# A change to a kernel

A Trainium2 kernel in raw Bass. Each change is traced through the code before it is run; then its result is given, and at the end why.

## The inputs

From the reference program:

~~~python
kernel_name = 'mk_flamingo_gated_d1_seqx_r8_75d11d'
~~~

The reference program's inputs, by name, type and shape:

~~~text
x: float32 [4, 512, 128]
ctx_1024: float32 [4, 77, 128]
mask_BxS2_bk0: bool [4, 77]
g_xattn: float32 [1]
g_ffn: float32 [1]
L0_xattn_W_Q: float32 [128, 128]
L0_xattn_b_Q: float32 [128]
L0_xattn_W_K: float32 [128, 128]
L0_xattn_b_K: float32 [128]
L0_xattn_W_V: float32 [128, 128]
L0_xattn_b_V: float32 [128]
L0_xattn_W_O: float32 [128, 128]
L0_xattn_b_O: float32 [128]
L0_ffn_Wr: float32 [128, 8]
L0_ffn_Wg: float32 [8, 128, 64]
L0_ffn_Wu: float32 [8, 128, 64]
L0_ffn_Wd: float32 [8, 64, 128]
L0_ffn_Sg: float32 [128, 128]
L0_ffn_Su: float32 [128, 128]
L0_ffn_Sd: float32 [128, 128]
L0_ffn_expert_bias: float32 [8]
~~~

## The kernel

This version passes the check below. Parts that the changes do not touch are left out, as marked.

~~~python
from contextlib import ExitStack
import concourse.bass as bass
from concourse import mybir
F32 = mybir.dt.float32
F32R = mybir.dt.float32r
U8 = mybir.dt.uint8
ALU = mybir.AluOpType
ACT = mybir.ActivationFunctionType
AX = mybir.AxisListType
P = 128
B = 4
S = 512
D = 128
NT = S // P
H = 16
DH = D // H
LK = 77
G = 4
HG = H // G
GR = HG * DH
TERMS = 3
KR = TERMS * GR
MR = 2 * H
GK = HG * LK
HALF = 2 * GK
NC = 5
CH = 2 * NC
GS = 436
E = 8
# ... lines 30 to 33 left out
EPS = 1e-5
QB = 3
PR = 4
HR = 4
# ... lines 38 to 44 stand in the diff
def kx_parts(half, c):
    parts = []
    if P * c < GK:
        parts.append((2 * half, 2 * half * GS + P * c))
    if P * c + chunk_rows(c) > GK:
        parts.append((2 * half + 1, 2 * half * GS + P + P * c))
# ... lines 51 to 83 stand in the diff
        order += [("mx", b, n) for b, n in max_due(step)]
        for stage in ("mt", "k"):
            order += [(stage, b) for b in due(stage, step)]
        order += [("vr", b, i) for b, i in repeats_due(step)]
# ... lines 88 to 93 stand in the diff
def build(nc, x, ctx, mask, mask_t, g_att, g_ffn, w_q, b_q, b_qx, w_k, b_k, w_v, b_v, w_o, b_o,
          w_r, w_g, w_u, w_d, s_g, s_u, s_d, e_bias, out):
    with ExitStack() as stack:
        def sb(name, shape, dt=F32):
            return stack.enter_context(nc.sbuf_tensor(name, shape, dt))
        def ps(name):
            return stack.enter_context(nc.psum_tensor(name, [P, 512], F32))
        def sem(name):
            return stack.enter_context(nc.semaphore(name))
# ... lines 103 to 106 left out
        WQ = sb("WQ", [D, D]); WK = sb("WK", [D, D]); WV = sb("WV", [D, D]); WO = sb("WO", [D, D])
        BQ = sb("BQ", [D, 1]); BV = sb("BV", [D, 1]); BO = sb("BO", [P, D])
        BK = sb("BK", [KR, G]); BQX = sb("BQX", [KR, G])
        GATES = sb("GATES", [P, 2]); TG = sb("TG", [P, 2])
        WR = sb("WR", [D, E]); EB = sb("EB", [P, E])
# ... lines 112 to 118 stand in the diff
        BVB = sb("BVB", [D, P])
        BIAS = sb("BIAS", [P, D])
        SEL = sb("SEL", [LK, 3, LK])
        VER = sb("VER", [P, NC, B])
        BD = sb("BD", [P, NC, H // 2, DH])
        MK = sb("MK", [KR, HG])
# ... lines 125 to 136 left out
        ST1 = sb("ST1", [P, B, NT, 6]); MV1 = sb("MV1", [P, B, NT, 2])
        VE1 = sb("VE1", [P, B, NT]); RS1 = sb("RS1", [P, B, NT])
        XN = sb("XN", [P, 2, NT, D]); XNT = sb("XNT", [D, 2, S])
        QH = sb("QH", [D, 2, S], F32R); QL = sb("QL", [D, 2, S], F32R)
        QX = sb("QX", [KR + MR, QB, G, S], F32R)
        KF = sb("KF", [KR, 2, G, LK]); KS = sb("KS", [KR, 2, G, LK], F32R)
        KX = sb("KX", [KR + MR, QB, G * GS], F32R)
# ... lines 144 to 150 stand in the diff
        ST2 = sb("ST2", [P, B, NT, 6]); MV2 = sb("MV2", [P, B, NT, 2])
        VE2 = sb("VE2", [P, B, NT]); RS2 = sb("RS2", [P, B, NT])
        XN2 = sb("XN2", [P, NT, D])
        X2H = sb("X2H", [D, B, S], F32R); X2L = sb("X2L", [D, B, S], F32R)
        WQX = PROB[:, 0, 0:TERMS * D].rearrange("p (g j r) -> p g j r", g=G, j=TERMS)
# ... lines 156 to 160 left out
        RA = sb("RA", [P, B, NT, E]); RB = sb("RB", [P, B, NT, E]); RW = sb("RW", [P, B, NT, E])
        RHL = sb("RHL", [P, B, NT, RR], F32R)
# ... lines 163 to 182 stand in the diff
        dve = sem("dve")
        prep = sem("prep")
        var1_ready = sem("var1_ready"); xn_ready = sem("xn_ready"); ql_ready = sem("ql_ready")
        ct_ready = sem("ct_ready"); cv_ready = sem("cv_ready"); ks_ready = sem("ks_ready"); ver_ready = sem("ver_ready"); den_ready = sem("den_ready")
        mhl_ready = sem("mhl_ready")
        bias_ready = sem("bias_ready")
        drained = sem("drained")
        at_ready = sem("at_ready"); x1_ready = sem("x1_ready"); var2_ready = sem("var2_ready")
        xn2_ready = sem("xn2_ready"); x2l_ready = sem("x2l_ready"); lg_ready = sem("lg_ready")
        dm_ready = sem("dm_ready"); rhl_ready = sem("rhl_ready")
# ... lines 193 to 199 stand in the diff
        filled = sem("filled")
        t1_done = sem("t1_done"); q_done = sem("q_done"); bo_done = sem("bo_done")
        s_done = sem("s_done"); pv_done = sem("pv_done");
        o_done = sem("o_done"); t2_done = sem("t2_done"); lg_done = sem("lg_done");
        gate_done = sem("gate_done"); rw_done = sem("rw_done"); y_chunk = sem("y_chunk"); y_done = sem("y_done")
        last_hidden = sem("last_hidden")
        PREP_MK, PREP_MI, PREP_TILE, PREP_SELE0, PREP_SEL, PREP_SELE, PREP_RV, PREP_AI, PREP_WO, PREP_BVB = range(1, 11)
        CT_READY = [1, 2, 3, 3]
        CONST_ID, CONST_RHL, CONST_PAD, CONST_BD, CONST_RANK = 1, 2, 3, 5, 6
        Q0_BANK = [sring[0], sring[1], acc[0], acc[1]]
# ... lines 210 to 217 left out
        def _(sp):
# ... lines 219 to 222 left out
            sp.dma_start(WV[:], w_v).then_inc(d_wv, 16)
            sp.dma_start(BQ[:], col(b_q)).then_inc(d_bq1, 16)
            sp.dma_start(X[:, 2], tok(x, 2)).then_inc(d_x[2], 16)
            sp.dma_start(X[:, 3], tok(x, 3)).then_inc(d_x[3], 16)
            sp.dma_start(GATES[:, 0:1], on_all(g_att, P)).then_inc(d_gate, 16)
            sp.dma_start(GATES[:, 1:2], on_all(g_ffn, P)).then_inc(d_gate, 16)
            def send_q(b):
                if b >= QB:
                    sp.wait_ge(s_done, CH * (b - QB + 1))
                sp.wait_ge(qh_ready, b)
                for term, src in enumerate((QH, QH, QL)):
                    if src is QL:
                        sp.wait_ge(ql_ready, b)
                    for g in range(G):
# ... lines 237 to 249 stand in the diff
            sp.dma_start(WGU[:, 1, EC * P:], s_u).then_inc(d_ffn, 16)
            sp.dma_start(WD[:, 0:EC, :], w_d.rearrange("(c e) f d -> (e f) c d", c=EC)).then_inc(d_ffn, 16)
            sp.dma_start(WD[:, EC, :], s_d).then_inc(d_ffn, 16)
            sp.dma_start(WR[:], w_r).then_inc(d_ffn, 16)
            sp.dma_start(WO[:], w_o).then_inc(d_att, 16)
            sp.dma_start(BV[:], col(b_v)).then_inc(d_att, 16)
            sp.dma_start(BO[:], on_all(b_o, P)).then_inc(d_att, 16)
            sp.dma_start(EB[:], on_all(e_bias, P)).then_inc(d_att, 16)
            send_q(1)
# ... lines 259 to 266 stand in the diff
            for half in range(2):
                tiles = slice(NT // 2 * half, NT // 2 * (half + 1))
                sp.wait_ge(out_ready, B + half)
                sp.dma_start(tok(out, B - 1)[:, tiles], OUT[:, (B - 1) % 2, tiles]).then_inc(d_out[B - 1], 16)
            for b in range(B):
                sp.wait_ge(d_out[b], 32 if b == B - 1 else 16)
        @block.gpsimd
        def _(pool):
            steps = [0]
            def step(ins):
                steps[0] += 1
                ins.then_inc(pool_step, 1)
                pool.wait_ge(pool_step, steps[0])
            step(pool.memset(ID[:], 0.0))
            pool.affine_select(out=ID[:], in_=ID[:], compare_op=ALU.not_equal, fill=1.0, base=0,
# ... lines 282 to 295 stand in the diff
                step(pool.tensor_scalar(AI[:, b, 0], ID[0:LK, 0:LK], VC[:, b:b + 1], None, ALU.mult))
                step(pool.tensor_scalar(SPREAD[:, b], INV[:, b], RV[:, b:b + 1], None, ALU.mult))
                pool.tensor_tensor(AI[:, b, 0], AI[:, b, 0], SPREAD[:, b], ALU.add).then_inc(mix_ready, 1)
# ... lines 299 to 303 left out
            pool.affine_select(out=BD[:], in_=BD[:], compare_op=ALU.is_ge, fill=0.0, base=LK - 1,
                               pattern=[[-P, NC], [LK, H // 2], [0, DH]], channel_multiplier=-1).then_inc(const_ready, 2)
            for e in range(E):
                last = pool.memset(RANK[:, e:e + 1], float(E - e))
# ... lines 308 to 315 stand in the diff
                pool.tensor_tensor(XR[:, b], X[:, b], BIAS[:].unsqueeze(1).to_broadcast([P, NT, D]), ALU.add).then_inc(xb_ready, 1)
            def denominators(b):
                if b == 0:
                    pool.wait_ge(ver_ready, 1)
                if b >= QB:
                    pool.wait_ge(pv_done, CH * (b - QB + 1))
                pool.tensor_tensor(VBD[:, b % QB].rearrange("p c a (t n) -> p c (a t) n", t=2)[:, :, 1:3], BD[:].rearrange("p c h d -> p c (h d)").unsqueeze(2).to_broadcast([P, NC, 2, D // 2]),
                                   VER[:, :, b:b + 1].unsqueeze(3).to_broadcast([P, NC, 2, D // 2]), ALU.mult).then_inc(den_ready, 1)
            def ffn_weights(part):
                pool.wait_ge(s_done, FFN_WEIGHTS[part])
# ... lines 326 to 329 left out
                elif part == 1:
                    pool.wait_ge(wffn_ready, 2)
                    pool.tensor_tensor(WRX[:, 1], WR[:], WRX[:, 0].bitcast(F32), ALU.subtract).then_inc(wffn_ready, 1)
                    pool.tensor_tensor(WGUL[:], WGU[:], WGUH[:].bitcast(F32), ALU.subtract).then_inc(wffn_ready, 1)
# ... lines 334 to 359 stand in the diff
                for b in due("pick", now):
                    pool.wait_ge(dm_ready, b + 1)
                    pool.tensor_tensor(EX[:, b], EULER[:], DM[:, b], ALU.pow).then_inc(ex_ready, 1)
        @block.scalar
        def _(act):
            nc.scalar.preload_act_table_set("natural_log_exp_and_others")
            act.dma_start(MASK8[:], mask.rearrange("(o b) k -> o b k", o=1).to_broadcast([LK, B, LK])).then_inc(d_mask, 16)
            act.dma_start(MASKT[:], mask_t).then_inc(d_mask, 16)
            act.dma_start(CTX[:], ctx.rearrange("b k d -> k b d")).then_inc(d_ctx, 16)
            act.dma_start(WQ[:], w_q).then_inc(d_wq, 16)
            act.dma_start(WK[:], w_k).then_inc(d_wk, 16)
            for term in range(TERMS):
# ... lines 372 to 377 stand in the diff
            repeated(WKX[:], WK).then_inc(wqx_ready, 1)
            def xnt(b):
                act.wait_ge(t1_done, b + 1)
                if b == 2:
# ... lines 382 to 393 stand in the diff
            def context(pair):
                act.wait_ge(ct_done, pair + 2)
                pairs = slice(2 * pair, 2 * pair + 2)
                both = post[:, 0:4 * LK].rearrange("p (b a k) -> p b a k", b=2, a=2)
                act.activation(CTV[:, pairs].rearrange("p b (r k) -> p b r k", r=3),
                               both[:, :, 1].unsqueeze(2).to_broadcast([D, 2, 3, LK]), ACT.Copy).then_inc(cv_ready, 1)
                if pair == 0:
                    act.activation(CTK[:, 1], both[:, 1, 0], ACT.Copy).then_inc(ct_ready, 1)
                else:
                    act.activation(CTK[:, pairs], both[:, :, 0], ACT.Copy).then_inc(ct_ready, 1)
                    act.activation(VER[:].rearrange("p c b -> p (c b)"), post[:, 4 * LK:4 * LK + NC * B], ACT.Copy).then_inc(ver_ready, 1)
            def first_queries(g):
                act.wait_ge(q0_done, g + 1)
                act.activation(QX[0:KR, 0, g], Q0_BANK[g][0:KR, :], ACT.Identity, bias=BQX[:, g:g + 1]).then_inc(q0h_ready, 1)
            def indicator(s):
                act.activation(KX[KR:KR + MR, s].rearrange("p (g c) -> p g c", g=G)[:, :, 0:GK]
                               .rearrange("p g (h k) -> p g h k", h=HG),
                               MI[KR:KR + MR, :].rearrange("p (g h) -> p g h", g=G).unsqueeze(3).to_broadcast([MR, G, HG, LK]),
                               ACT.Copy).then_inc(ind_ready, 1)
            def kx(b, heads=range(HG)):
                act.wait_ge(ks_ready, b + 1)
                if b >= QB:
                    act.wait_ge(s_done, CH * (b - QB + 1))
                for h in heads:
                    act.activation(KX[0:KR, b % QB].rearrange("p (g c) -> p g c", g=G)[:, :, LK * h:LK * h + LK],
                                   KS[:, b % 2].bitcast(F32), ACT.Copy, scale=MK[:, h:h + 1]).then_inc(kx_ready, 1)
            def exp(n):
                rows = chunk_rows(n % NC)
                act.wait_ge(s_done, n + 1)
                if n >= PR:
                    act.wait_ge(pv_done, n - PR + 1)
                act.activation(PROB[0:rows, n % PR], sring[n % 2][0:rows, :], ACT.Exp, scale=DH ** -0.5).then_inc(exp_ready, 1)
            def inverse(b, half):
                n = 2 * b + half
                num, den = (slice(0, 64), slice(64, P)) if half == 0 else (slice(64, P), slice(0, 64))
                act.wait_ge(pv_done, NC * (n + 1))
                act.activation(LD[num], acc[n % 2][den, :], ACT.Ln).then_inc(ln_ready, 1)
                act.wait_ge(ln_ready, n + 1)
                if n >= 2:
                    act.wait_ge(at_ready, n - 1)
                act.activation(RD[num], LD[num], ACT.Exp, scale=-1.0).then_inc(rd_ready, 1)
# ... lines 435 to 444 stand in the diff
            first_queries(3)
# ... lines 446 to 466 stand in the diff
                    act.wait_ge(drained, DRAIN[("up", n - 2)] + 1)
                act.activation(SL[:, n % 2], sring[n % 2][:], ACT.Silu).then_inc(silu_ready, 1)
            for now in range(CHUNKS + FFN):
                if now < CHUNKS:
                    exp(now)
                else:
                    silu(now - CHUNKS)
# ... lines 474 to 485 stand in the diff
                for b in due("x2h", now):
                    x2h(b)
        @block.vector
        def _(v):
            steps = [0]
            def step(ins):
                steps[0] += 1
                ins.then_inc(dve, 1)
                v.wait_ge(dve, steps[0])
# ... lines 495 to 507 left out
            def ln1_stats(b):
                v.wait_ge(d_x[b], 16)
                stats(X, ST1, MV1, b, var1_ready)
            def ln1_apply(b):
                v.wait_ge(rs1_ready, b + 1)
                if b >= 2:
                    v.wait_ge(t1_done, b - 1)
                for t in range(NT):
                    v.tensor_scalar(XN[:, b % 2, t], X[:, b, t], MV1[:, b, t, 0:1], RS1[:, b, t:t + 1],
                                    ALU.subtract, ALU.mult).then_inc(xn_ready, 1)
            def ql(b):
                v.wait_ge(q_done, b)
# ... lines 520 to 526 stand in the diff
                v.scalar_tensor_tensor(QX[lo, 0, g], Q0_BANK[g][lo, :], BQX[lo, g:g + 1], QX[lo, 0, g].bitcast(F32),
# ... lines 528 to 534 stand in the diff
                                BK[:].unsqueeze(2).to_broadcast([KR, G, LK]), ALU.add).then_inc(drained, 1)
                v.wait_ge(drained, DRAIN[("k", b)] + 1)
                if b >= 2:
                    v.wait_ge(kx_ready, HG * (b - 1))
                step(v.tensor_copy(KS[:, b % 2], KF[:, b % 2]))
                lo = slice(GR, 2 * GR)
                v.tensor_tensor(KS[lo, b % 2], KF[lo, b % 2], KS[lo, b % 2].bitcast(F32), ALU.subtract).then_inc(ks_ready, 1)
            def keys_vr(b, i):
                bank = full(("vr", b, i))
                first, last = 4 * i, min(4 * i + 4, NC)
                if i == 0 and b >= QB:
                    v.wait_ge(pv_done, CH * (b - QB + 1))
                v.tensor_tensor(VBD[:, b % QB, first:last].rearrange("p c a (t n) -> p c (a t) n", t=2)[:, :, 0:4:3],
                                bank[:, 0:(last - first) * D].rearrange("p (c a n) -> p c a n", a=2, n=D // 2),
                                BD[:, first:last].rearrange("p c h d -> p c (h d)").unsqueeze(2).to_broadcast([P, last - first, 2, D // 2]),
                                ALU.mult).then_inc(drained, 1)
            def maximum(b, n):
                bank = full(("mx", b, n))
                t, j = max_unit(b, n)
                h0, h1 = MAXJ[j]
                v.tensor_reduce(MX[:, b, t, h0:h1], bank[:, 0:(h1 - h0) * LK].rearrange("p (h k) -> p h k", k=LK), AX.X, ALU.max).then_inc(drained, 1)
            def split_max(b):
                v.wait_ge(drained, DRAIN[("mx", b, 3 * NT - 1)] + 1)
                mx = MX[:, b].rearrange("p t (g r) -> p (t g) r", g=G)
                hl = MHL[:, b].rearrange("p t g m r -> p (t g) m r")
                step(v.tensor_scalar(hl[:, :, 0, :], mx, -1.0, None, ALU.mult))
# ... lines 561 to 573 stand in the diff
            def routing_rows(b):
                v.tensor_tensor(RWT[:, b].rearrange("p (t n) -> p t n", t=NT), full(("rt", b))[:, 0:P].unsqueeze(1).to_broadcast([P, NT, P]),
                                TILE[:].unsqueeze(2).to_broadcast([P, NT, P]), ALU.mult).then_inc(drained, 1)
            def normalise(b, half):
# ... lines 578 to 582 left out
                v.tensor_tensor(AT[num], acc[n % 2][num, :], RD[num], ALU.mult).then_inc(at_ready, 1)
            def last_normalise(part):
                n = 2 * B - 1
                num, den, toks = slice(64, P), slice(0, 64), slice(S // 2 * part, S // 2 * (part + 1))
# ... lines 587 to 595 left out
            def residual(b):
# ... lines 597 to 608 left out
            def x2l(b):
# ... lines 610 to 615 left out
            def pick(b, k, logits):
# ... lines 617 to 624 left out
            def first_pick(b):
# ... lines 626 to 645 left out
            def finish_rows(b):
# ... lines 647 to 649 left out
                bank = y_bank[b % 2]
                v.tensor_tensor(OUT[:, b % 2].rearrange("p t d -> p (t d)"), bank[:], XR[:, b].rearrange("p t d -> p (t d)"), ALU.add).then_inc(out_ready, 1)
            def first_keys(h):
                v.wait_ge(ks_ready, 1)
                v.tensor_scalar(KX[0:KR, 0].rearrange("p (g c) -> p g c", g=G)[:, :, LK * h:LK * h + LK],
                                KS[:, 0].bitcast(F32), MK[:, h:h + 1], None, ALU.mult).then_inc(kx_ready, 1)
            v.wait_ge(const_ready, CONST_ID)
            v.tensor_reduce(MK[:], ID[0:KR, 0:KR].rearrange("p (j h d) -> p h j d", j=TERMS, h=HG), AX.XY, ALU.add).then_inc(prep, 1)
            v.tensor_reduce(MI[KR:KR + MR].rearrange("p (g h) -> p g h", g=G), ID[KR:KR + MR, KR:KR + MR].rearrange("p (g j h) -> p g h j", g=G, j=2), AX.X, ALU.add).then_inc(prep, 1)
            v.tensor_reduce(TILE[:], ID[:].rearrange("p (t r) -> p t r", t=NT), AX.X, ALU.add).then_inc(prep, 1)
            v.tensor_reduce(SELE0[:], ID[:].rearrange("p (t j e) -> p e t j", t=NT, j=4)[:, :, :, 0:2], AX.XY, ALU.add).then_inc(prep, 1)
            v.tensor_copy(SEL[:], ID[0:LK, 0:LK].unsqueeze(1).to_broadcast([LK, 3, LK])).then_inc(prep, 1)
            v.wait_ge(prep, PREP_SELE0)
            v.tensor_copy(SELE[:], SELE0[:].unsqueeze(2).to_broadcast([P, E, FE])).then_inc(prep, 1)
            ln1_stats(0)
            v.wait_ge(d_mask, 32)
# ... lines 666 to 700 stand in the diff
                bank = full(("up", n))
                if n < HR:
# ... lines 703 to 708 left out
                if n == FFN - 1:
                    for at in (slice(0, S // 2), slice(S // 2, S)):
                        v.tensor_tensor(HID[:, n % HR, at], SL[:, n % 2, at], bank[:, at], ALU.mult).then_inc(last_hidden, 1)
                elif c == FC - 1:
                    v.tensor_tensor(HID[:, n % HR], SL[:, n % 2], bank[:], ALU.mult).then_inc(drained, 1)
# ... lines 714 to 769 left out
            for half in range(2):
                v.wait_ge(y_done, B + half)
                tiles = slice(NT // 2 * half, NT // 2 * (half + 1))
                v.tensor_tensor(OUT[:, (B - 1) % 2, tiles], (y_bank[(B - 1) % 2], post)[half][:].rearrange("p (t d) -> p t d", t=NT)[:, tiles],
                                XR[:, B - 1, tiles], ALU.add).then_inc(out_ready, 1)
        @block.tensor
# ... lines 776 to 800 stand in the diff
                pe.matmul(post[:, 0:LK], CTX[:, 0], AI[:, 0, 0], start=True, stop=True).then_inc(ct_done, 1)
            def context(pair):
# ... lines 803 to 805 left out
                for b in (2 * pair, 2 * pair + 1):
                    at = 2 * LK * (b - 2 * pair)
                    last = pe.matmul(post[:, at:at + 2 * LK], CTX[:, b], AI[:, b].rearrange("p a k -> p (a k)"), start=True, stop=True)
                if pair == 1:
                    for c in range(NC):
                        at = P * c % LK
                        last = pe.matmul(post[:, 4 * LK + B * c:4 * LK + B * c + B], SEL[:].rearrange("p a k -> p (a k)")[:, at:at + P], VE[:],
# ... lines 813 to 816 left out
            def keys_k(b):
                bank = drained_bank(("k", b))
                pe.wait_ge(ct_ready, CT_READY[b])
                for g in range(G):
                    last = pe.matmul(bank[0:KR, LK * g:LK * g + LK], WKX[:, g].rearrange("p a r -> p (a r)"), CTK[:, b],
                                     start=True, stop=True)
                last.then_inc(filled, 1)
            def keys_vr(b, i):
                bank = drained_bank(("vr", b, i))
                pe.wait_ge(cv_ready, b // 2 + 1)
                for c in range(4 * i, min(4 * i + 4, NC)):
                    at = P * c % LK
                    last = pe.matmul(bank[:, D * (c - 4 * i):D * (c - 4 * i + 1)], CTV[:, b, at:at + P], WV[:], start=True, stop=True)
                last.then_inc(filled, 1)
            def maximum(b, n):
                bank = drained_bank(("mx", b, n))
# ... lines 833 to 835 left out
                while h < h1:
                    g, end = h // HG, min(h1, (h // HG + 1) * HG)
                    at = GS * g + LK * (h - HG * g)
# ... lines 839 to 842 left out
            def max_rows(b):
                bank = drained_bank(("mt", b))
                pe.wait_ge(mhl_ready, b + 1)
                pe.transpose(bank[:, 0:P], MHL[:, b].rearrange("p t g m r -> p (t g m r)").bitcast(F32), ID[:]).then_inc(filled, 1)
# ... lines 847 to 857 left out
            def weigh(n):
                b, i = n // CH, n % CH
# ... lines 860 to 863 left out
                if i == 0:
                    pe.wait_ge(den_ready, b + 1)
                    pe.wait_ge(drained, DRAIN[("vr", b, 0)] + 1)
                if i == NC - 1:
                    pe.wait_ge(drained, DRAIN[("vr", b, 1)] + 1)
                pe.wait_ge(exp_ready, n + 1)
                last = pe.matmul(acc[(2 * b + half) % 2][:], VBD[0:rows, b % QB, c, half], PROB[0:rows, n % PR],
                                 start=(c == 0), stop=(c == NC - 1))
# ... lines 872 to 877 stand in the diff
                last.then_inc(o_done, 1)
            def t2(b):
                pe.wait_ge(xn2_ready, NT * (b + 1))
                for t in range(NT):
                    last = pe.transpose(post[:, P * t:P * t + P], XN2[:, t], ID[:])
                last.then_inc(t2_done, 1)
            def logits(b):
# ... lines 885 to 887 left out
                for t in range(NT):
                    toks = slice(P * t, P * t + P)
                    at = 2 * E * t
# ... lines 891 to 893 left out
            def routing_rows(b):
                pe.wait_ge(rhl_ready, b + 1)
                bank = drained_bank(("rt", b))
                pe.transpose(bank[:, 0:P], RHL[:, b].rearrange("p t r -> p (t r)").bitcast(F32), ID[:]).then_inc(filled, 1)
            def split_product(bank, w, c, b, done):
                at = slice(P * c, P * c + P)
# ... lines 900 to 902 left out
            def gate_up(n):
# ... lines 904 to 910 left out
                if c < EC:
# ... lines 912 to 916 left out
                    pe.wait_ge(drained, DRAIN[("rt", b)] + 1)
                    pe.matmul(rw_bank[:], SELE[:, 2 * c:2 * c + 2].rearrange("p e f -> p (e f)"), RWT[:, b], start=True, stop=True).then_inc(rw_done, 1)
            def down(n):
                b, k = n // FC, n % FC
                b, c = ffn_chunk(n)
                bank = y_bank[b % 2]
                if n < FFN - 1:
# ... lines 924 to 929 stand in the diff
                    pe.wait_ge(lg_ready, B)
                first, final = ((0,), (NT - 1,)) if b < B - 1 else ((0, NT // 2), (NT // 2 - 1, NT - 1))
                if k == 0 and b >= 2:
                    pe.wait_ge(out_ready, b - 1)
                for t in range(NT):
                    if n == FFN - 1 and t % (NT // 2) == 0:
                        pe.wait_ge(last_hidden, t // (NT // 2) + 1)
                    if b == B - 1 and t == NT // 2:
                        bank = post
                    last = pe.matmul(bank[:, D * t:D * t + D], HID[:, n % HR, P * t:P * t + P], WDG[:, c],
# ... lines 940 to 942 left out
                last.then_inc(y_done if k == FC - 1 else y_chunk, 1)
            pe.wait_ge(const_ready, CONST_ID)
# ... lines 945 to 951 stand in the diff
            keys_k(0)
            for g in range(1, G):
                first_queries(g)
            pe.wait_ge(mix_ready, 1)
            context(0)
            pe.wait_ge(kx_ready, HG)
            for n in range(3 * NT):
# ... lines 959 to 989 stand in the diff
                        pe.wait_ge(wffn_ready, 4)
                    gate_up(now - CHUNKS)
                for b, n in max_due(now):
                    if n == 0:
                        pe.wait_ge(kx_ready, HG * (b + 1))
                        pe.wait_ge(d_q[b], 16 * TERMS * G)
                    maximum(b, n)
                for b in due("t1", now):
                    t1(b)
                for b in due("q", now):
                    q(b)
                for _ in due("bo", now):
# ... lines 1002 to 1047 left out
~~~

## The check

Each version is built for the chip and then run in the instruction-level simulator with its race detector on. The run must end, and the outputs must be finite and agree with the reference within bounds. A version can fail by a data race, a semaphore race, a deadlock, NaN or inf, wrong values, a read of memory that it has not written, or a refusal by the build. The simulator fills memory that was never written with NaN and refuses most reads of bytes that still belong to an earlier tile. The race detector takes semaphore waits and drains, with what follows from them, as order. Queue order serves between TensorE's matmuls and transposes, except in the row-tile case below; on another engine it does not order a compute instruction's write after an earlier compute instruction's read, whatever the distance. It also counts as data races, when nothing orders them, two engines on one PSUM bank and 32-partition quadrant, reads included; two matmuls from different row tiles of one tiling mode into one bank and quadrant; and two Pool instructions in which different Q7 cores both read or both write the same 16 partitions, the cores being counted from each operand's start partition. A wait on an engine's compute instruction covers its earlier compute instructions. Most reads of SBUF or PSUM bytes last written under another tensor's name are refused, padding included.

## Change 1, to the kernel above

~~~diff
--- before.py
+++ after.py
@@ -38,7 +38,7 @@
 LAG = 2
 CHUNKS = CH * B
 FFN = FC * B
-MAX_RUN = {1: [2, 2, 2, 2, 2, 2], 2: [2, 2, 2, 2, 2, 1, 1], 3: [2, 2, 2, 2, 2, 1, 1]}
+MAX_RUN = [2, 2, 2, 2, 2, 1, 1]
 MAXJ = [(0, 6), (6, 12), (12, 16)]
 def chunk_rows(c):
     return min(P, HALF - P * c)
@@ -51,33 +51,31 @@
     return parts
 STEP = {
     "ln1_stats": [None, None, 0, 6], "ln1_apply": [None, None, 1, 8],
-    "t1": [None, None, 2, 12], "xnt": [None, None, 1, 12], "q": [None, None, 3, 14],
-    "qh": [None, None, 2, 12], "ql": [None, None, 4, 14],
-    "k": [None, None, 4, 14], "kx": [None, 0, 4, 14], "vr": [0, 5, 8, 16], "den": [None, 3, 9, 16],
-    "mx": [None, 2, 9, 20], "split_max": [None, 7, 16, 26], "mt": [None, 8, 17, 27],
+    "t1": [None, None, 3, 11], "xnt": [None, None, 2, 11], "q": [None, None, 4, 13],
+    "qh": [None, None, 3, 12], "ql": [None, None, 5, 13],
+    "k": [None, None, 4, 14], "kx": [None, None, 4, 14], "vr": [1, 5, 8, 16], "den": [None, None, None, 16],
+    "mx": [None, 0, 9, 20], "split_max": [None, 6, 16, 26], "mt": [None, 7, 17, 27],
     "inverse0": [9, 16, 25, 37], "normalise0": [10, 18, 27, 39], "inverse1": [12, 22, 31, None], "normalise1": [14, 24, 33, None],
     "last_normalise": [41, 42],
-    "project": [15, 24, 34, 47], "residual": [15, 25, 35, 47], "ln2": [17, 27, 36, 48], "t2": [19, 29, 39, 50],
-    "x2h": [18, 28, 38, 50], "x2l": [19, 29, 39, 50], "logits": [20, 30, 41, 51], "sum": [20, 31, 41, 50], "first_pick": [21, 32, 44, 50], "pick": [23, 33, 45, 51],
+    "project": [15, 24, 34, 47], "residual": [15, 25, 35, 47], "ln2": [17, 27, 36, 48], "t2": [18, 28, 39, 49],
+    "x2h": [17, 27, 38, 49], "x2l": [18, 28, 39, 49], "logits": [19, 29, 41, 50], "sum": [19, 30, 41, 49], "first_pick": [20, 31, 44, 49], "pick": [22, 32, 45, 50],
     "weights": [24, 34, 46, 52], "rt": [27, 35, 48, 54],
-    "wo": [3], "bo": [4], "bias": [5],
+    "ind": [None, 6, 8], "wo": [0], "bo": [1], "bias": [1],
 }
 FFN_WEIGHTS = [11, 12, 13]
 def due(stage, step):
     return [b for b, at in enumerate(STEP[stage]) if at == step]
+K1_AT = 7
 def max_unit(b, n):
     return (n % NT, n // NT) if b == 0 else (n // len(MAXJ), n % len(MAXJ))
 def max_due(step):
-    due_now = []
-    for b in range(1, B):
-        run, at = MAX_RUN[b], step - STEP["mx"][b]
-        if 0 <= at < len(run):
-            due_now += [(b, n) for n in range(sum(run[:at]), sum(run[:at + 1]))]
-    return due_now
+    return [(b, n) for b in range(B) if STEP["mx"][b] is not None and 0 <= step - STEP["mx"][b] < len(MAX_RUN)
+            for n in range(sum(MAX_RUN[:step - STEP["mx"][b]]), sum(MAX_RUN[:step - STEP["mx"][b] + 1]))]
 def repeats_due(step):
     return [(b, i) for b in range(B) for i in range(2) if STEP["vr"][b] + i == step]
 def drain_order():
-    order = [("k", 0)] + [("mx", 0, n) for n in range(3 * NT)] + [("mt", 0), ("k", 1)]
+    order = [("k", 0)] + [("mx", 0, n) for n in range(K1_AT + 1)] + [("k", 1)]
+    order += [("mx", 0, n) for n in range(K1_AT + 1, 3 * NT)] + [("mt", 0)]
     for step in range(CHUNKS + FFN):
         if step >= CHUNKS:
             order.append(("up", step - CHUNKS))
@@ -88,6 +86,14 @@
         order += [("rt", b) for b in due("rt", step)]
     return order
 DRAIN = {use: n for n, use in enumerate(drain_order())}
+USES = drain_order()
+RING = 3
+ROWS = [2, 3, 3, 3]
+ROWS_DONE = [sum(ROWS[:b + 1]) for b in range(B)]
+def ring_bank(n):
+    return n % RING if n < DRAIN[("up", 0)] else (n - DRAIN[("up", 0)]) % 2
+def ring_before(n):
+    return max([m for m in range(n) if ring_bank(m) == ring_bank(n)], default=None)
 def ffn_chunk(n):
     b, k = n // FC, n % FC
     return b, (k - 1) % FC if b < B - 1 else k
@@ -112,7 +118,7 @@
         WGU = sb("WGU", [D, 2, FC * P])
         WD = sb("WD", [P, FC, D])
         ID = sb("ID", [P, P])
-        NEG_HALF = sb("NEG_HALF", [P, NT]); EULER = sb("EULER", [P, NT])
+        NEG_HALF = sb("NEG_HALF", [P, NT]); SMALL = sb("SMALL", [P, 1]); EULER = sb("EULER", [P, NT])
         RANK = sb("RANK", [P, E])
         WKX = sb("WKX", [D, G, TERMS, GR])
         WOG = sb("WOG", [D, D])
@@ -144,7 +150,6 @@
         VBD = sb("VBD", [P, QB, NC, 2, P])
         MX = sb("MX", [P, B, NT, H])
         MHL = sb("MHL", [P, B, NT, G, 2, HG], F32R)
-        MT = sb("MT", [P, 2, P], F32R)
         PROB = sb("PROB", [P, PR, S])
         LD = sb("LD", [P, S]); RD = sb("RD", [P, S])
         AT = sb("AT", [D, S])
@@ -163,20 +168,19 @@
         RWT = sb("RWT", [P, B, S], F32R)
         AR = sb("AR", [P, 2, S])
         SL, HID, OUT = XNT, PROB, XN
-        dring = [ps("dring0"), ps("dring1")]
+        dring = [ps(f"dring{i}") for i in range(RING)]
         sring = [ps("sring0"), ps("sring1")]
         acc = [ps("acc0"), ps("acc1")]
-        pre = ps("pre")
         post = ps("post")
-        rw_bank, y_bank = acc[0], [pre, acc[1]]
+        rw_bank, y_bank = acc[0], [dring[2], acc[1]]
+        pre = [acc[1], sring[0], post, post]
         d_x = [sem(f"d_x{b}") for b in range(B)]
         d_mask = sem("d_mask"); d_ctx = sem("d_ctx"); d_att = sem("d_att"); d_ffn = sem("d_ffn")
         d_wq = sem("d_wq"); d_wk = sem("d_wk"); d_wv = sem("d_wv"); d_gate = sem("d_gate"); d_bq = sem("d_bq"); d_bq1 = sem("d_bq1")
         d_bk = sem("d_bk")
         d_q = [sem(f"d_q{b}") for b in range(B)]
-        d_m = [sem(f"d_m{b}") for b in range(B)]
         d_out = [sem(f"d_out{b}") for b in range(B)]
-        pool_step = sem("pool_step"); mix_ready = sem("mix_ready")
+        pool_step = sem("pool_step"); mix_ready = sem("mix_ready"); ls_ready = sem("ls_ready")
         const_ready = sem("const_ready")
         xb_ready = sem("xb_ready"); rs1_ready = sem("rs1_ready"); rs2_ready = sem("rs2_ready")
         ex_ready = sem("ex_ready"); wffn_ready = sem("wffn_ready")
@@ -193,7 +197,7 @@
         ar_ready = sem("ar_ready"); out_ready = sem("out_ready")
         wqx_ready = sem("wqx_ready"); q0h_ready = sem("q0h_ready"); q0l_ready = sem("q0l_ready")
         ct_done = sem("ct_done"); q0_done = sem("q0_done")
-        tanh_ready = sem("tanh_ready"); ind_ready = sem("ind_ready"); m0_ready = sem("m0_ready")
+        tanh_ready = sem("tanh_ready"); ind_ready = sem("ind_ready"); m_ready = sem("m_ready")
         xnt_ready = sem("xnt_ready"); qh_ready = sem("qh_ready"); kx_ready = sem("kx_ready")
         exp_ready = sem("exp_ready"); ln_ready = sem("ln_ready"); rd_ready = sem("rd_ready")
         x2h_ready = sem("x2h_ready"); silu_ready = sem("silu_ready")
@@ -237,13 +241,6 @@
                         rows = slice(GR * g, GR * g + GR)
                         sp.dma_start(QX[GR * term:GR * term + GR, b % QB, g, :].bitcast(F32),
                                      src[rows, b % 2, :].bitcast(F32)).then_inc(d_q[b], 16)
-            def send_max(b):
-                if b >= QB:
-                    sp.wait_ge(s_done, CH * (b - QB + 1))
-                sp.wait_ge(drained, DRAIN[("mt", b)] + 1)
-                for t in range(NT):
-                    sp.dma_start(QX[KR:KR + MR, b % QB, :, P * t:P * t + P].bitcast(F32),
-                                 MT[MR * t:MR * t + MR, b % 2].bitcast(F32).unsqueeze(1).to_broadcast([MR, G, P])).then_inc(d_m[b], 16)
             sp.dma_start(WGU[:, 0, 0:EC * P].rearrange("d (e f) -> d e f", e=E), w_g.rearrange("e d f -> d e f")).then_inc(d_ffn, 16)
             sp.dma_start(WGU[:, 1, 0:EC * P].rearrange("d (e f) -> d e f", e=E), w_u.rearrange("e d f -> d e f")).then_inc(d_ffn, 16)
             sp.dma_start(WGU[:, 0, EC * P:], s_g).then_inc(d_ffn, 16)
@@ -259,8 +256,6 @@
             for now in range(CHUNKS):
                 for b in due("q", now):
                     send_q(b)
-                for b in due("mt", now):
-                    send_max(b)
             for b in range(B - 1):
                 sp.wait_ge(out_ready, b + 1)
                 sp.dma_start(tok(out, b), OUT[:, b % 2]).then_inc(d_out[b], 16)
@@ -282,14 +277,13 @@
                                pattern=[[-1, P]], channel_multiplier=1).then_inc(const_ready, 1)
             step(pool.memset(NEG_HALF[:], -0.5))
             step(pool.memset(EULER[:], 2.718281828459045))
+            step(pool.memset(SMALL[:], EPS))
             pool.memset(RHL[:].bitcast(F32), 0.0).then_inc(const_ready, 1)
             pad = KX[:].rearrange("p s (g c) -> p (s g) c", g=G)[:, :, GK:GS]
             pool.memset(pad.bitcast(F32), 0.0).then_inc(const_ready, 1)
             def rstd(mv, ve, rs, b, ready):
                 step(pool.tensor_scalar(ve[:, b], mv[:, b, :, 1], EPS, None, ALU.add))
                 pool.tensor_tensor(rs[:, b], ve[:, b], NEG_HALF[:], ALU.pow).then_inc(ready, 1)
-            pool.wait_ge(var1_ready, 1)
-            rstd(MV1, VE1, RS1, 0, rs1_ready)
             pool.wait_ge(prep, PREP_RV)
             step(pool.tensor_tensor(AI[:, :, 1], ID[0:LK, 0:LK].unsqueeze(1).to_broadcast([LK, B, LK]), VE[:].unsqueeze(2).to_broadcast([LK, B, LK]), ALU.mult))
             def mixing(b):
@@ -308,8 +302,6 @@
                 if e < E - 1:
                     step(last)
             last.then_inc(const_ready, 1)
-            pool.wait_ge(var1_ready, 2)
-            rstd(MV1, VE1, RS1, 1, rs1_ready)
             def residual_bias(b):
                 pool.wait_ge(d_x[b], 16)
                 pool.wait_ge(bias_ready, 1)
@@ -334,26 +326,26 @@
                 else:
                     pool.wait_ge(tanh_ready, 1)
                     pool.tensor_scalar(WDG[:], WD[:], TG[:, 1:2], None, ALU.mult).then_inc(wffn_ready, 1)
-            pool.wait_ge(const_ready, CONST_BD)
+            pool.wait_ge(const_ready, CONST_RANK)
             denominators(0)
             pool.wait_ge(var1_ready, 3)
             rstd(MV1, VE1, RS1, 2, rs1_ready)
+            pool.wait_ge(xn_ready, NT * 3)
+            denominators(1)
+            residual_bias(0)
+            residual_bias(1)
+            denominators(2)
+            pool.wait_ge(var1_ready, 4)
+            rstd(MV1, VE1, RS1, 3, rs1_ready)
             for now in range(CHUNKS + FFN):
                 for part, at in enumerate(FFN_WEIGHTS):
                     if at == now:
                         ffn_weights(part)
+                for b in due("project", now):
+                    if 1 <= b < B - 1:
+                        residual_bias(b + 1)
                 for b in due("den", now):
-                    pool.wait_ge(s_done, now)
                     denominators(b)
-                for _ in due("bias", now):
-                    residual_bias(0)
-                for b in due("ln1_stats", now):
-                    if b == 3:
-                        pool.wait_ge(var1_ready, 4)
-                        rstd(MV1, VE1, RS1, 3, rs1_ready)
-                for b in due("project", now):
-                    if b + 1 < B:
-                        residual_bias(b + 1)
                 for b in due("residual", now):
                     pool.wait_ge(var2_ready, b + 1)
                     rstd(MV2, VE2, RS2, b, rs2_ready)
@@ -372,6 +364,13 @@
                 act.dma_start(BQX[GR * term:GR * term + GR, :], b_qx).then_inc(d_bq, 16)
             def repeated(wx, w):
                 return act.activation(wx, w[:].rearrange("p (g r) -> p g r", g=G).unsqueeze(2).to_broadcast([D, G, TERMS, GR]), ACT.Copy)
+            def first_rstd(b):
+                act.wait_ge(var1_ready, b + 1)
+                act.activation(VE1[:, b], MV1[:, b, :, 1], ACT.Ln, bias=SMALL[:]).then_inc(ls_ready, 1)
+                act.wait_ge(ls_ready, b + 1)
+                act.activation(RS1[:, b], VE1[:, b], ACT.Exp, scale=-0.5).then_inc(rs1_ready, 1)
+            act.wait_ge(const_ready, CONST_RHL)
+            first_rstd(0)
             act.wait_ge(d_wq, 16)
             repeated(WQX, WQ).then_inc(wqx_ready, 1)
             act.wait_ge(d_wk, 16)
@@ -382,12 +381,12 @@
                     act.wait_ge(q0_done, G)
                 if b == 3:
                     act.wait_ge(q_done, 1)
-                act.activation(XNT[:, b % 2], pre[:], ACT.Copy).then_inc(xnt_ready, 1)
+                act.activation(XNT[:, b % 2], pre[b][:], ACT.Copy).then_inc(xnt_ready, 1)
             def qh(b):
                 act.wait_ge(q_done, b)
                 if b >= 3:
                     act.wait_ge(d_q[b - 2], 16 * TERMS * G)
-                act.activation(QH[:, b % 2], pre[:], ACT.Identity, bias=BQ[:]).then_inc(qh_ready, 1)
+                act.activation(QH[:, b % 2], pre[b][:], ACT.Identity, bias=BQ[:]).then_inc(qh_ready, 1)
             def first_context():
                 act.wait_ge(ct_done, 1)
                 act.activation(CTK[:, 0], post[:, 0:LK], ACT.Copy).then_inc(ct_ready, 1)
@@ -435,10 +434,11 @@
             def x2h(b):
                 act.wait_ge(t2_done, b + 1)
                 act.activation(X2H[:, b], post[:], ACT.Copy).then_inc(x2h_ready, 1)
+            xnt(0)
             first_context()
-            xnt(0)
             act.wait_ge(d_bq, 48)
             first_queries(0)
+            first_rstd(1)
             first_queries(1)
             kx(0, range(HG // 2))
             first_queries(2)
@@ -446,21 +446,22 @@
             context(0)
             act.wait_ge(prep, PREP_MI)
             indicator(0)
+            xnt(1)
             context(1)
-            xnt(1)
             act.wait_ge(d_bq1, 16)
             qh(1)
+            kx(1)
             act.wait_ge(d_gate, 32)
             act.activation(TG[:], GATES[:], ACT.Tanh).then_inc(tanh_ready, 1)
             nc.scalar.preload_act_table_set("natural_log_exp_and_others")
-            def first_rows(t):
-                act.wait_ge(filled, DRAIN[("mt", 0)] + 1)
-                act.activation(QX[KR:KR + MR, 0, :, P * t:P * t + P],
-                               dring[DRAIN[("mt", 0)] % 2][MR * t:MR * t + MR, 0:P].unsqueeze(1).to_broadcast([MR, G, P]), ACT.Copy).then_inc(m0_ready, 1)
-            for t in range(NT // 2):
-                first_rows(t)
-            indicator(1)
-            indicator(2)
+            def max_rows(b, t):
+                if b >= QB:
+                    act.wait_ge(s_done, CH * (b - QB + 1))
+                act.wait_ge(filled, DRAIN[("mt", b)] + 1)
+                act.activation(QX[KR:KR + MR, b % QB, :, P * t:P * t + P],
+                               dring[ring_bank(DRAIN[("mt", b)])][MR * t:MR * t + MR, 0:P].unsqueeze(1).to_broadcast([MR, G, P]), ACT.Copy).then_inc(m_ready, 1)
+            for t in range(ROWS[0]):
+                max_rows(0, t)
             def silu(n):
                 act.wait_ge(gate_done, n + 1)
                 if n >= 2:
@@ -474,12 +475,17 @@
                 for half in range(2):
                     for b in due(f"inverse{half}", now):
                         inverse(b, half)
-                if now == STEP["kx"][1]:
-                    kx(1)
+                for b in due("mt", now):
+                    max_rows(b, 0)
+                    max_rows(b, 1)
+                for b in due("mt", now - 1):
+                    max_rows(b, 2)
                 for b in due("xnt", now):
                     xnt(b)
                 for b in due("qh", now):
                     qh(b)
+                for s in due("ind", now):
+                    indicator(s)
                 for b in range(2, B):
                     if 0 <= now - STEP["kx"][b] < HG:
                         kx(b, [now - STEP["kx"][b]])
@@ -520,7 +526,7 @@
                 v.wait_ge(qh_ready, b)
                 if b >= 3:
                     v.wait_ge(d_q[b - 2], 16 * TERMS * G)
-                v.scalar_tensor_tensor(QL[:, b % 2], pre[:], BQ[:], QH[:, b % 2].bitcast(F32), ALU.add, ALU.subtract).then_inc(ql_ready, 1)
+                v.scalar_tensor_tensor(QL[:, b % 2], pre[b][:], BQ[:], QH[:, b % 2].bitcast(F32), ALU.add, ALU.subtract).then_inc(ql_ready, 1)
             def first_queries(g):
                 lo = slice(2 * GR, KR)
                 v.wait_ge(q0h_ready, g + 1)
@@ -528,7 +534,7 @@
                                        ALU.add, ALU.subtract).then_inc(q0l_ready, 1)
             def full(use):
                 v.wait_ge(filled, DRAIN[use] + 1)
-                return dring[DRAIN[use] % 2]
+                return dring[ring_bank(DRAIN[use])]
             def keys_k(b):
                 bank = full(("k", b))
                 v.tensor_tensor(KF[:, b % 2], bank[0:KR, 0:GK].rearrange("p (g k) -> p g k", g=G),
@@ -561,13 +567,10 @@
                 v.scalar_tensor_tensor(hl[:, :, 1, :], mx, -1.0, hl[:, :, 0, :].bitcast(F32), ALU.mult, ALU.subtract).then_inc(mhl_ready, 1)
             def max_rows(b):
                 bank = full(("mt", b))
-                if b == 3:
-                    v.wait_ge(d_m[1], 16 * NT)
-                v.tensor_copy(MT[:, b % 2], bank[:, 0:P]).then_inc(drained, 1)
-            def first_rows():
-                bank = full(("mt", 0))
-                for t in range(NT // 2, NT):
-                    last = v.tensor_copy(QX[KR:KR + MR, 0, :, P * t:P * t + P], bank[MR * t:MR * t + MR, 0:P].unsqueeze(1).to_broadcast([MR, G, P]))
+                if b >= QB:
+                    v.wait_ge(s_done, CH * (b - QB + 1))
+                for t in range(ROWS[b], NT):
+                    last = v.tensor_copy(QX[KR:KR + MR, b % QB, :, P * t:P * t + P], bank[MR * t:MR * t + MR, 0:P].unsqueeze(1).to_broadcast([MR, G, P]))
                     if t < NT - 1:
                         mark(last)
                 last.then_inc(drained, 1)
@@ -666,35 +669,35 @@
             mark(v.tensor_scalar(VC[:], MASKT[:], -1.0, 1.0, ALU.mult, ALU.add))
             step(v.tensor_copy(INV[:], MASK8[:]))
             step(v.tensor_reduce(NV[:], INV[:], AX.X, ALU.add))
+            ln1_apply(0)
             step(v.tensor_scalar(NV1[:], NV[:], -1.0, float(LK), ALU.mult, ALU.add))
             mark(v.tensor_scalar(ALLM[:], NV1[:], 0.0, None, ALU.is_equal))
-            ln1_apply(0)
             step(v.tensor_scalar(NV1[:], NV1[:], 1.0, None, ALU.max))
             mark(v.tensor_tensor(VE[:], VC[:], ALLM[:], ALU.add))
             step(v.reciprocal(RNV[:], NV1[:]))
             mark(v.scalar_tensor_tensor(AI[:, 0, 0], ID[0:LK, 0:LK], VC[:, 0:1], ID[0:LK, 0:LK], ALU.mult, ALU.mult))
             step(v.tensor_tensor(RV[:], RNV[:], VC[:], ALU.mult))
             v.scalar_tensor_tensor(AI[:, 0, 0], INV[:, 0], RV[:, 0:1], AI[:, 0, 0], ALU.mult, ALU.add).then_inc(prep, 2)
+            ln1_stats(1)
             v.wait_ge(d_bk, 48)
             keys_k(0)
             for h in range(HG // 2, HG):
                 first_keys(h)
             first_queries(0)
+            ln1_apply(1)
             first_queries(1)
             for n in range(3 * NT):
                 maximum(0, n)
-                if n == 0:
-                    ln1_stats(1)
                 if n == 1:
                     first_queries(2)
                 if n == 3:
-                    ln1_apply(1)
                     first_queries(3)
-                if n == 9:
+                if n == 6:
                     ql(1)
+                if n == K1_AT:
+                    keys_k(1)
             split_max(0)
-            first_rows()
-            keys_k(1)
+            max_rows(0)
             v.wait_ge(const_ready, CONST_BD)
             def hidden(n):
                 b, c = ffn_chunk(n)
@@ -776,25 +779,30 @@
         def _(pe):
             def drained_bank(use):
                 n = DRAIN[use]
-                if n >= 2:
-                    pe.wait_ge(drained, n - 1)
-                return dring[n % 2]
+                before = ring_before(n)
+                if before is not None:
+                    pe.wait_ge(drained, before + 1)
+                    if USES[before][0] == "mt":
+                        pe.wait_ge(m_ready, ROWS_DONE[USES[before][1]])
+                return dring[ring_bank(n)]
             def spin(bank, times):
                 for _ in range(times):
                     pe.matmul(bank[:, 0:P], ID[:], ID[:], start=True, stop=True)
             def t1(b):
                 if b == 1:
-                    pe.wait_ge(xnt_ready, 1)
+                    pe.wait_ge(q0l_ready, 1)
+                if b == 2:
+                    pe.wait_ge(bias_ready, 1)
                 if b >= 2:
                     pe.wait_ge(qh_ready, b - 1)
                     pe.wait_ge(ql_ready, b - 1)
                 for t in range(NT):
                     pe.wait_ge(xn_ready, NT * b + t + 1)
-                    last = pe.transpose(pre[:, P * t:P * t + P], XN[:, b % 2, t], ID[:])
+                    last = pe.transpose(pre[b][:, P * t:P * t + P], XN[:, b % 2, t], ID[:])
                 last.then_inc(t1_done, 1)
             def q(b):
                 pe.wait_ge(xnt_ready, b + 1)
-                pe.matmul(pre[:], WQ[:], XNT[:, b % 2], start=True, stop=True).then_inc(q_done, 1)
+                pe.matmul(pre[b][:], WQ[:], XNT[:, b % 2], start=True, stop=True).then_inc(q_done, 1)
             def first_context():
                 pe.wait_ge(d_ctx, 16)
                 pe.wait_ge(prep, PREP_AI)
@@ -872,6 +880,9 @@
                 last.then_inc(pv_done, 1)
             def project(b):
                 pe.wait_ge(at_ready, 2 * b + 2)
+                if b == 0:
+                    pe.wait_ge(qh_ready, B - 1)
+                    pe.wait_ge(ql_ready, B - 1)
                 pe.wait_ge(*((lg_ready, b) if b >= 1 else (bias_ready, 1)))
                 for t in range(NT):
                     last = pe.matmul(post[:, D * t:D * t + D], AT[:, P * t:P * t + P], WOG[:], start=True, stop=True)
@@ -924,6 +935,7 @@
                     pe.wait_ge(drained, DRAIN[("up", n)] + 1)
                 if k == 0 and b == 0:
                     pe.wait_ge(wffn_ready, 5)
+                    pe.wait_ge(drained, DRAIN[("up", 0)])
                 if k == 0 and b == 1:
                     pe.wait_ge(at_ready, 2 * B)
                 if k == 0 and b == B - 1:
@@ -945,7 +957,7 @@
             spin(acc[1], 17)
             t1(0)
             first_context()
-            spin(acc[1], 2)
+            spin(sring[1], 2)
             pe.wait_ge(wqx_ready, 2)
             pe.wait_ge(xnt_ready, 1)
             first_queries(0)
@@ -959,31 +971,34 @@
                 if n % NT == 0:
                     pe.wait_ge(q0l_ready, n // NT + 2)
                 if n in (2, 3, 4, 7, 9, 10, 11):
-                    spin(sring[0], 2)
+                    spin(sring[1], 2)
+                if n == 3:
+                    t1(1)
                 if n == 5:
+                    q(1)
+                if n == 7:
                     pe.wait_ge(mix_ready, B - 1)
                     pe.wait_ge(prep, PREP_SEL)
                     context(1)
-                if n == 6:
-                    t1(1)
-                if n == 8:
-                    q(1)
                 maximum(0, n)
-            spin(sring[0], 2)
+                if n == K1_AT:
+                    keys_k(1)
+            spin(sring[1], 2)
             max_rows(0)
-            keys_k(1)
-            spin(sring[0], 3)
+            spin(sring[1], 3)
             pe.wait_ge(d_wv, 16)
             pe.wait_ge(drained, DRAIN[("mt", 0)] + 1)
-            pe.wait_ge(m0_ready, NT // 2)
-            pe.wait_ge(kx_ready, HG)
+            pe.wait_ge(m_ready, ROWS_DONE[0])
             pe.wait_ge(const_ready, CONST_PAD)
             for now in range(CHUNKS + FFN + LAG):
                 if now < CHUNKS:
+                    if now == 0:
+                        pe.wait_ge(ql_ready, 1)
                     if now % CH == 0:
                         pe.wait_ge(ind_ready, min(now // CH + 1, QB))
                         if now > 0:
-                            pe.wait_ge(d_m[now // CH], 16 * NT)
+                            pe.wait_ge(drained, DRAIN[("mt", now // CH)] + 1)
+                            pe.wait_ge(m_ready, ROWS_DONE[now // CH])
                     scores(now)
                 elif now < CHUNKS + FFN:
                     if now == CHUNKS:
~~~

### Trace

1. Hunks in order.
- Tables: `MAX_RUN` becomes one list, `STEP` shifts, and `"ind"` and `K1_AT` appear. `k` of batch 1 moves inside the first maxima.
- `ring_bank`, `ring_before`, `ROWS` are new: three drain banks until `up 0`, then two.
- `SMALL` is added and `MT` goes. `pre` becomes `[acc[1], sring[0], post, post]` and `y_bank[0]` is `dring[2]`.
- Semaphores: `d_m` and `m0_ready` go; `ls_ready` and `m_ready` come.
- SP: `send_max` goes.
- Pool: `SMALL` memset; rstd 0 and 1 leave; denominators 0 to 2 and `residual_bias` 0 and 1 run before the loop; `wait_ge(s_done, now)` goes.
- ACT: `first_rstd`, `max_rows`, and a new order of `xnt`, `kx(1)`, `indicator`.
- DVE: `ln1_*` are reordered; `max_rows` writes QX directly.
- PE: new bank waits, and t1/q/spin/context move.

2. Space. PSUM: 3 + 2 + 2 + 1 = 8 banks. SBUF: `MT` frees 1024 bytes per partition and `SMALL` adds 4 before padding. Closed.

3. rstd on ACT. `SMALL` is written by `step(pool.memset(SMALL[:], EPS))`, ahead of the `RHL` memset that brings `const_ready` to 2. ACT waits `CONST_RHL` = 2. VE1 is written with `ls_ready`, then `wait_ge(ls_ready, b + 1)` precedes the Exp. `rs1_ready` now has two producers: can Pool's increment stand in for ACT's? Pool's `rstd(…, 2, …)` needs `var1_ready` 3, from DVE's step 0, after `ln1_apply(1)` waited `rs1_ready` 2. So 1 and 2 are ACT's, 3 and 4 Pool's. Closed.

4. DVE prologue. `ln1_apply(0)` leaves the gap between the ALLM `mark` and the in-place max on NV1. Does that expose the NV1 read? The instructions formerly between wait only on `rs1_ready`, which no ALLM completion feeds, so their removal takes away no order on that pair. `mark`'s definition is left out; nothing printed turns this into a new fault.

5. Prologue banks. `t1(0)` writes acc[1]; `xnt_ready` 1 is waited before any `first_queries`, so acc[1] is free for g = 3. At n = 0 PE waits `q0l_ready` 2, which frees sring[0] and sring[1]; the spins in sring[1] begin at n = 2. `t1(1)` at n = 3 writes sring[0], also guarded by `q0l_ready` 1. `q(1)` at n = 5 waits `xnt_ready` 2. Scores(0) overwrites sring[0] after `pe.wait_ge(ql_ready, 1)`, and ql waits `qh_ready`, so both readers are done.

6. Prologue cycle? DVE `ql(1)` after maximum 6 waits ACT `qh(1)`; that sits behind ACT `context(1)`, hence PE's n = 7 `context(1)`. PE reaches it with no result DVE produces after ql: maximum 6 is use 7, predecessor use 4, drained 5. The printed `mix_ready` 3 comes from Pool, whose `prep` wait is met earlier; PE's further context waits are left out. ACT `kx(1)` then waits `ks_ready` 2 from DVE `keys_k(1)` after maximum 7; PE issues it at the same place as `K1_AT`. `first_rstd(1)` needs `ln1_stats(1)`, issued before DVE blocks. No cycle.

7. Drain order. Uses: k0 = 0, mx0..7 = 1..8, k1 = 9, mx8..11 = 10..13, mt0 = 14 in bank 2. PE and DVE issue exactly this. `mt0` waits drained 12 (predecessor 11). Use 17 reuses bank 2 and waits drained 15 plus `m_ready` 2.

8. Max rows. KR = 96, MR = 32. Could ACT and DVE collide reading one bank? ACT reads quadrants below `ROWS[b]`, DVE the rest, and the Trainium skill's PSUM page says different quadrants of one bank may be accessed together. ACT counts 2, then 3 per batch: 2, 5, 8, 11 = `ROWS_DONE`. PE waits both `drained` and `m_ready` at 0, 10, 20, 30. Batch 3 reuses QX slot 0 after `s_done` 10 on both engines. The fp32 PSUM source is written as F32R by ACT and DVE, which makes it a legal matmul operand.

9. Can PE block on row 2 before feeding ACT? mt1 is at step 7, row 2 at ACT step 8 after exp(8). The third use after mt1 is mx(2,1) at step 9: scores(8) is already issued. For mt2 (17) the third use is mx(3,1) at 20, row 2 at 18. mt3 is followed by rt0 and rt1, then `up`; m_ready 11 is reached at step 28. Closed.

10. `post`. `bo` moves to step 1, before weigh(0); formerly weigh(0)'s `den_ready` ordered ACT's context(1) reads. Is there order now? PE waits `m_ready` 2 before the loop, and that ACT instruction follows `context(1)` on ACT; a wait covers earlier ones. Then `t1(2)` at 3 waits `bias_ready` 1, `t1(3)` at 11 waits `qh_ready` and `ql_ready` 2, and project(0) waits 3 and 3 with B - 1 = 3. Where `bo` writes is left out; these waits fit `post`.

11. Loop lag. ACT `xnt(2)` at 2 waits PE's t1 at 3; scores(3) needs only exp(1). `qh(2)` at 3 waits q at 4; scores(4) needs exp(2). The same shape holds for 11/11 and 12/13, and for `x2h` at 17 with t2 at 18. `ln1_apply(2)` at 1 needs Pool rstd 2, reached after `ver_ready`. `ln1_apply(3)` at 8 needs rstd 3; Pool's preceding `bias_ready` wait is met at DVE step 1, whose `bo` follows maxima needing only DVE step 0's drains. Late: sum(3) at DVE 49 waits logits at PE 50; gate_up(10) there follows rt2, drained at 48. The printed waits close; the remainder of `gate_up` is left out.

12. Denominators. Slots 1 and 2 are first uses, and VER is covered by the `ver_ready` wait for b = 0; batch 3 waits `pv_done` 10. The removed `s_done` wait protected no VBD bytes. XR is declared in left-out lines; if it shares X, `xn_ready` 12 already covers `ln1_apply` of 0 and 1 before those residual sums.

13. `kx_ready`. Could kx(1)'s increments satisfy HG early? They need `ks_ready` 2, after DVE's two `first_keys` and ACT's own two. Closed. indicator(1) at 6 and (2) at 8 precede the waits at 10 and 20. Batch 1 maxima at step 0 wait `kx_ready` 8 and `d_q[1]`; `send_q(1)` on SP needs only qh/ql 1.

14. `dring[2]` as y bank. From `up 0` uses alternate on banks 0 and 1, rt2 and rt3 included. down(0) waits `drained, DRAIN[("up", 0)]`, so every earlier use is read by DVE; ACT's mt reads are covered by `m_ready` 11 at now = 30. Batch 2 waits `out_ready` 1.

15. Split timing. b = 1 maxima cover steps 0..6 with split at 6; b = 2 covers 9..15, split 16; b = 3 covers 20..26, split 26. `split_max` waits the last drain itself. PE's mt follows `mhl_ready`.

16. Weighing. No printed line gives an unguarded access. The riskiest is PE's reuse of a drain bank that ACT now reads, closed by `pe.wait_ge(m_ready, ROWS_DONE[USES[before][1]])`; next is `post` shared by bo, t1 and project, closed by step 10. What remains is in left-out lines. The forecast is a pass.

Verdict before the run: it passes the check (chance of passing: 77 in 100).

### Result

The version passed the check.

## Why change 1 passed

A near version failed with a data race:

~~~text
PsumBankConflict: PSUM bank conflict (core 0): PE WRITE(acc1) and the earlier Activation READ(acc1) both use PSUM bank 6, partitions 0-31, and nothing orders them: the earlier instruction is Activation instruction #13 and engine PE is only synchronized with Activation instructions through #10.
Prior Instruction I-268 : ACT Activation wait:S[t1_done]>=1 out=[dt.float32@XNT_set:[[1024, 128], [1, 512]]] in=[dt.float32@acc1_set:[[512, 128], [1, 512]], 0, 1, 0] func=ActivationFunctionType.Copy  update:S[xnt_ready]++1
[cut]
~~~

From that version to this one:

~~~diff
--- before.py
+++ after.py
@@ -958,5 +958,5 @@
             t1(0)
             first_context()
-            spin(acc[1], 2)
+            spin(sring[1], 2)
             pe.wait_ge(wqx_ready, 2)
             pe.wait_ge(xnt_ready, 1)
~~~

The place most easily broken is acc[1]. After the change `pre` is `[acc[1], sring[0], post, post]`, so `t1(0)` transposes into acc[1] and ACT's `xnt(0)` reads it with `act.activation(XNT[:, b % 2], pre[b][:], ACT.Copy)`. PE does not wait for that read until `pe.wait_ge(xnt_ready, 1)`, which stands after `first_context()` and the second spin. Before the change `t1` wrote the separate bank `pre`, so `spin(acc[1], 2)` at that point met no ACT read.

The line that keeps it right is `spin(sring[1], 2)`. The near version keeps `spin(acc[1], 2)` there: its message names PE WRITE(acc1) against the earlier Activation READ(acc1), an ACT Copy from acc1 to XNT that waits on `t1_done` and increments `xnt_ready`, which is `xnt(0)`. PE was synchronized with Activation only through #10; the read is #13.

The rule comes from the message and the PSUM skill page: two engines on one bank and quadrant need order between them. sring[1] has no earlier reader there. acc[1] is next written by first queries for g = 3, after the `xnt_ready` wait.

On a chip. No chip run of this version is shown, and a pass in the simulator leaves that open.

The trace in hindsight. The deciding step is 5, but only in part: it closes acc[1] for `first_queries` with `xnt_ready` 1, and passes over the `spin(sring[1], 2)` between `t1(0)` and that wait, where the near version raced. Its statement that the spins in sring[1] begin at n = 2 is false: this spin runs in sring[1] before `first_queries(0)`. Step 16 ranks the drain-bank reuse as riskiest; that hazard is guarded, yet the near run's fault lay elsewhere.

Steps 4, 6, 10, 11 and 12 touch left-out lines (`mark`, context waits, `bo`, the rest of `gate_up`, the declaration of XR), and each says so. The pass settles those doubts for the simulator only.

To carry over. When a change moves a transpose's output into a PSUM bank that filler matmuls also use, check every filler between that write and PE's wait on the other engine's read of the bank.
